# Modulated linear-attention block with feed-forward and token-shift channel mix

A Trainium2 kernel in raw Bass, and a series of changes to it. Each change is traced through the code, then its result is given.

Each engine runs its own stream, and semaphores alone order the streams. `steps(step)` runs t = 0 to 16 as a software pipeline in which sample t is in attention while samples t-1 to t-4 are in later stages, up to the normalisation in `n3` and the channel mix that reads its transpose. SBUF buffers such as `x2` rotate by sample number, and the eight PSUM banks are shared between stages. After the loop, straight-line code on the compute engines finishes samples 13, 14 and 15. The last sample is handled per chunk c, with VectorE producing `x2_end` and its normalised rows, TensorE transposing those rows, and ScalarE modulating them into `h2[1]`.

## The inputs

The reference program's inputs, by name, type and shape:

~~~text
L0_attn_x: float32 [16, 256, 128]
L0_attn_Wq: float32 [128, 128]
L0_attn_bq: float32 [128]
L0_attn_Wk: float32 [128, 128]
L0_attn_bk: float32 [128]
L0_attn_Wv: float32 [128, 128]
L0_attn_bv: float32 [128]
L0_attn_Wo: float32 [128, 128]
L0_attn_bo: float32 [128]
L0_attn_W1: float32 [128, 512]
L0_attn_b1: float32 [512]
L0_attn_W2: float32 [512, 128]
L0_attn_b2: float32 [128]
L0_attn_g1: float32 [128]
L0_attn_beta1: float32 [128]
L0_attn_g2: float32 [128]
L0_attn_beta2: float32 [128]
L0_ffn_W_r: float32 [128, 128]
L0_ffn_W_k: float32 [128, 128]
L0_ffn_W_v: float32 [128, 128]
L0_ffn_mu_r: float32 [128]
L0_ffn_mu_k: float32 [128]
L0_c: float32 [16, 128]
L0_wmod: float32 [128, 768]
~~~

## The kernel

This version passes the check below. Parts that the changes do not touch are left out, as marked.

~~~python
from contextlib import ExitStack
import numpy as np
import concourse.bass as bass
from concourse import mybir
F32 = mybir.dt.float32
BF16 = mybir.dt.bfloat16
ALU = mybir.AluOpType
ACT = mybir.ActivationFunctionType
S, L, D = 16, 256, 128
NC = L // 128
H, DH = 16, 8
FF = 4
EPS_ATTN = 1e-6
EPS_LN = 1e-5
WARM = 8
MIX_AT = 2
G1, BETA1, MU, B1, BQ, B2, G2, BETA2, BO, COLS = (S + i for i in (0, 1, 2, 4, 8, 9, 10, 11, 12, 15))
CA, CB, SA, SB, MOVE, KEEP, FIRST, SABO, KINDS = 0, 1, 2, 3, 4, 6, 8, 10, 11
G_ROW, GB_ROW, GATE_ROW = range(3)
R_W, K_W = range(2)
BV_PARTS = ((0, 2), (2, 8), (8, 16))
GM_PARTS = ((0, 2), (2, 6), (6, 11), (11, 16))
LAST = S - 1
def build(nc, a, out, scratch):
    with ExitStack() as ctx:
        def sb(name, shape, dt=F32):
            return ctx.enter_context(nc.sbuf_tensor(name, shape, dt))
        def sem(name):
            return ctx.enter_context(nc.semaphore(name))
        banks = [ctx.enter_context(nc.psum_tensor(f"bank{i}", [128, 512], F32)) for i in range(8)]
# ... lines 31 to 37 left out
        wmod = sb("wmod", [128, 6 * D])
        ident = sb("ident", [128, 128])
        ones = sb("ones", [128, 1])
        headmask = sb("headmask", [128, H, DH])
# ... lines 42 to 46 left out
        beta1_b2 = sb("beta1_b2", [128, 1])
        neg1 = sb("neg1", [128, 1])
        table_load = sb("table_load", [128, 1])
        tanh_c = sb("tanh_c", [128, S])
        silu2 = sb("silu2", [128, S])
        siluT = sb("siluT", [128, S])
        modT = sb("modT", [128, KINDS, S])
        bv_in_rows = sb("bv_in_rows", [S, D])
        gate_sign, gate_pos, gate_size, gates = (sb(n, [128, 2, S]) for n in ("gate_sign", "gate_pos", "gate_size", "gates"))
        gate_cols = sb("gate_cols", [128, 3, S])
        warm = sb("warm", [128, 128])
        mod_rows = sb("mod_rows", [S, 3, D])
        bv_rows = sb("bv_rows", [S, D])
        bias3 = sb("bias3", [3, D])
        bias_k = sb("bias_k", [3, D])
        part_mask = sb("part_mask", [3, 2])
        high = [sb(f"high{i}", [3, D], BF16) for i in range(2)]
        rest = sb("rest", [3, D])
        bias_parts = sb("bias_parts", [128, D], BF16)
        x_all = sb("x_all", [128, S * NC, D])
        bv_row = sb("bv_row", [128, S, D])
        gm_rows = sb("gm_rows", [128, S, 3, D])
        n1 = [sb(f"n1_{p}", [128, NC, D]) for p in range(2)]
        hT = [sb(f"hT{p}", [128, L]) for p in range(2)]
        exp_k = sb("exp_k", [128, NC, D])
        k_sb = sb("k_sb", [128, NC, D])
        k_pair = sb("k_pair", [128, D])
        exp_q = sb("exp_q", [128, L])
        relu_q = sb("relu_q", [128, L])
        qT = sb("qT", [128, L])
        a_sb = sb("a_sb", [128, D + 1])
        wv_mod = sb("wv_mod", [128, D])
        ksum = a_sb[:, D:D + 1]
        kv_raw = sb("kv_raw", [128, D])
        kvs = sb("kvs", [128, D + H])
        den = sb("den", [128, NC, H])
        rden = sb("rden", [128, NC, H])
        att = sb("att", [128, NC, D])
        attT = sb("attT", [128, L])
        ny = sb("ny", [128, NC, D])
        x1T = sb("x1T", [128, L])
        hid = sb("hid", [128, FF, L])
        z1 = sb("z1", [128, NC, D])
        xb = sb("xb", [128, NC, D])
        x2 = [sb(f"x2_{p}", [128, NC, D]) for p in range(3)]
        n3, n3_end = sb("n3", [128, NC, D]), sb("n3_end", [128, NC, D])
        keepT = sb("keepT", [128, 2, L])
        mixT = sb("mixT", [128, 2, L])
        tanh_r = sb("tanh_r", [128, NC, D])
        relu_k = sb("relu_k", [128, L])
        ksqT = sb("ksqT", [128, L])
        wv_gate = [sb(f"wv_gate{p}", [128, D]) for p in range(4)]
        prod = sb("prod", [128, NC, D])
        out_sb = [sb(f"out_sb{p}", [128, NC, D]) for p in range(2)]
        xb_last = sb("xb_last", [128, NC, D])
        x2_end = sb("x2_end", [128, NC, D])
        mix_now = sb("mix_now", [128, 2, D])
        mix_prev = sb("mix_prev", [128, 2, D])
        h2 = [sb(f"h2_{p}", [128, 1 + L]) for p in range(3)]
        shift_n3 = sb("shift_n3", [128, NC])
        relu_last, ksq_last = sb("relu_last", [128, L]), sb("ksq_last", [128, L])
        tanh_last, prod_last, out_last = (sb(n, [128, NC, D]) for n in ("tanh_last", "prod_last", "out_last"))
        NORMS = ("n1", "ny", "z", "n3", "end")
        stats = {n: sb(f"stats_{n}", [128, NC, 6]) for n in NORMS}
        mv = {n: sb(f"mv_{n}", [128, NC, 2]) for n in NORMS}
        vare = {n: sb(f"vare_{n}", [128, NC]) for n in NORMS}
        rstd = {n: sb(f"rstd_{n}", [128, NC]) for n in NORMS}
        x_in = [sem(f"x_in{i}") for i in range(3)]
        cols_loaded, kq_loaded = sem("cols_loaded"), sem("kq_loaded")
        wmod_loaded = [sem(f"wmod_loaded{i}") for i in range(2)]
        wvo_loaded, w12_loaded, mix_loaded = map(sem, ("wvo_loaded", "w12_loaded", "mix_loaded"))
        bv_loaded, bias_loaded, bv_stored, rows_stored = map(sem, ("bv_loaded", "bias_loaded", "bv_stored", "rows_stored"))
        bv_in = [sem(f"bv_in{i}") for i in range(len(BV_PARTS))]
        gm_in = [sem(f"gm_in{i}") for i in range(len(GM_PARTS))]
        stored = [sem(f"stored{p}") for p in range(2)]
        stored_last = [sem(f"stored_last{c}") for c in range(NC)]
        const_pool, const_dve = sem("const_pool"), sem("const_dve")
        tanh_c_ok, silu_ok = sem("tanh_c_ok"), sem("silu_ok")
        warm_ok, gates_turned, rows_ok = sem("warm_ok"), sem("gates_turned"), sem("rows_ok")
        cols_mm, bv_mm, bias_mm, b1_mm = map(sem, ("cols_mm", "bv_mm", "bias_mm", "b1_mm"))
        bq_ok, b1_ok = sem("bq_ok"), sem("b1_ok")
        parts, cols_ok, bv_ok = sem("parts"), sem("cols_ok"), sem("bv_ok")
        gate_ok, shift_cols = sem("gate_ok"), sem("shift_cols")
        (hT_mm, u_mm, x1T_mm, v_mm, k_mm, q_mm, attT_mm, w1a_mm, w1b_mm, h2T_mm, y_mm, aks_mm, z_mm, r_mm,
         kk_mm, kv_mm) = map(sem, ("hT_mm u_mm x1T_mm v_mm k_mm q_mm attT_mm w1a_mm w1b_mm h2T_mm y_mm aks_mm "
                                   "z_mm r_mm kk_mm kv_mm").split())
        (hT_ok, x1T_ok, expk_ok, expq_ok, attT_ok, hida_ok, hidb_ok, keep_ok, a_ok, tanh_ok, reluk_ok, ksq_ok) = map(
            sem, ("hT_ok x1T_ok expk_ok expq_ok attT_ok hida_ok hidb_ok keep_ok a_ok tanh_ok reluk_ok "
                 "ksq_ok").split())
        (n1_ok, ny_ok, n3_ok, k_ok, q_ok, wvm_ok, kvr_ok, den_ok, rden_ok, att_ok, z1_ok, x2_ok, mix_ok,
         prod_ok) = map(sem, ("n1_ok ny_ok n3_ok k_ok q_ok wvm_ok kvr_ok den_ok rden_ok att_ok z1_ok x2_ok mix_ok "
# ... lines 138 to 141 left out
        hid_last, vare_last, shift_ok, mixw_ok = map(sem, ("hid_last", "vare_last", "shift_ok", "mixw_ok"))
        x2_last, n3_last, z_last, h2T_last, kk_last, r_last, v_last, h2_ok, relu_last_ok, ksq_last_ok, tanh_last_ok, \
            prod_last_ok, out_last_ok = ([sem(f"{n}{c}") for c in range(NC)] for n in (
                "x2_last n3_last z_last h2T_last kk_last r_last v_last h2_ok relu_last_ok ksq_last_ok tanh_last_ok "
                "prod_last_ok out_last_ok").split())
        s16_ok, kv_ok, xb_ok, wvg_ok, out_ok, pair_ok = map(sem, "s16_ok kv_ok xb_ok wvg_ok out_ok pair_ok".split())
# ... lines 148 to 151 left out
        def chunked(bank):
            return bank[:, 0:NC * D].rearrange("p (c d) -> p c d", c=NC)
        def steps(step):
            for t in range(S + 1):
                step(t)
        def live(s):
            return 0 <= s < S
        def draining(t):
            return t >= S
        def part_of(parts, s):
            return next(i for i, (first, end) in enumerate(parts) if first <= s < end)
        def gate_tile(s):
            return wv_gate[s % 4]
        def hidden_bank(t):
            return banks[3] if draining(t) else banks[6]
        def need(eng, signal, count, most=S):
            count = min(count, most)
            if count > 0:
                eng.wait_ge(signal, count)
        block = ctx.enter_context(nc.Block())
        @block.sync
        def _(sp):
# ... lines 174 to 182 left out
            def load_bv(i):
                first, end = BV_PARTS[i]
                sp.dma_start(bv_row[:, first:end, :],
                             scratch["bv"][first:end, :].unsqueeze(0).broadcast_to([128, end - first, D])).then_inc(bv_in[i], 16)
            def load_gm(i):
                first, end = GM_PARTS[i]
                sp.dma_start(gm_rows[:, first:end, :, :],
                             scratch["rows"][first:end, :, :].unsqueeze(0).broadcast_to([128, end - first, 3, D])).then_inc(
                                 gm_in[i], 16)
            load_bv(0)
# ... lines 193 to 211 left out
        def _(act):
# ... lines 213 to 220 left out
            def mod_col(kind, s):
                return modT[:, kind, s:s + 1]
            def keep_first(s):
                nc.scalar.activation(keepT[:, :, 0:1], modT[:, FIRST:FIRST + 2, s:s + 1], ACT.Copy)
            def keep(i, s):
                nc.scalar.activation(keepT[:, i, 1:L], banks[2][:, 0:L - 1], ACT.Identity, scale=mod_col(KEEP + i, s),
                                     bias=mod_col(SB, s)).then_inc((keep_ok, keepk_ok)[i], 1)
            def step(t):
# ... lines 229 to 238 left out
                if live(t - 4):
                    need(act, mix_ok, sc)
                    need(act, h2T_mm, sc + 1)
                    if sc == 0:
                        act.wait_ge(shift_cols, 2)
# ... lines 244 to 290 left out
            def squared_relu(bank, relu, square, part, relu_signal, signal, count):
                nc.scalar.activation(relu[:, part], bank[:, part], ACT.Relu).then_inc(relu_signal, 1)
                act.wait_ge(relu_signal, count)
                nc.scalar.activation(square[:, part], relu[:, part], ACT.Square).then_inc(signal, 1)
# ... lines 295 to 299 left out
            def hidden_of_last(f):
                bank = banks[3] if f >= 2 else banks[7]
                nc.scalar.activation(hid[:, f, :], bank[:, f % 2 * L:(f % 2 + 1) * L], ACT.Relu,
                                     bias=b1_cols[:, f:f + 1]).then_inc(hid_last, 1)
            def h2_of(s, tile, signal):
                act.wait_ge(h2T_mm, s + 1)
                nc.scalar.activation(tile[:, 1:1 + L], banks[2][:, 0:L], ACT.Identity, scale=mod_col(CB, s),
                                     bias=mod_col(SB, s)).then_inc(signal, 1)
# ... lines 308 to 318 left out
            for c in range(NC):
                last = nc.scalar.activation(n3[:, c, :], x2[s14 % 3][:, c, :], ACT.Identity, scale=rstd["n3"][:, c:c + 1],
                                            bias=shift_n3[:, c:c + 1])
            last.then_inc(n3_ok, 1)
# ... lines 323 to 326 left out
            def h2_of_last(c):
                act.wait_ge(h2T_last[c], 1)
                nc.scalar.activation(h2[1][:, 1 + c * 128:1 + (c + 1) * 128], banks[(7, 3)[c]][:, 0:128], ACT.Identity,
                                     scale=mod_col(CB, LAST), bias=mod_col(SB, LAST)).then_inc(h2_ok[1], 1)
            def squared_relu_of_last(c):
                act.wait_ge(kk_last[c], 1)
                squared_relu(banks[(0, 2)[c]], relu_last, ksq_last, (c0, c1)[c], relu_last_ok[c], ksq_last_ok[c], 1)
            def tanh_of_last(c):
                act.wait_ge(r_last[c], 1)
                nc.scalar.activation(tanh_last[:, c, :], banks[(4, 1)[c]][:, c * D:(c + 1) * D], ACT.Tanh,
                                     scale=0.5).then_inc(tanh_last_ok[c], 1)
# ... lines 338 to 352 left out
        def _(pool):
            nc.gpsimd.memset(ident[:, :], 0.0).then_inc(const_pool, 1)
            nc.gpsimd.memset(headmask[:, :, :], 1.0).then_inc(const_pool, 1)
            pool.wait_ge(const_pool, 2)
            nc.gpsimd.affine_select(out=ident[:, :], in_=ident[:, :], compare_op=ALU.not_equal, fill=1.0, base=0,
                                    pattern=[[-1, 128]], channel_multiplier=1).then_inc(const_pool, 1)
            nc.gpsimd.affine_select(out=headmask[:, :, :], in_=headmask[:, :, :], compare_op=ALU.is_ge, fill=0.0,
# ... lines 360 to 365 left out
            def norm_scale(name, count):
                need(pool, mv_ok[name], count)
                nc.gpsimd.tensor_tensor(vare[name][:, :], mv[name][:, :, 1], eps[:, :], ALU.add).then_inc(vare_ok[name], 1)
                need(pool, vare_ok[name], count)
                nc.gpsimd.tensor_tensor(rstd[name][:, :], vare[name][:, :], power[:, :], ALU.pow).then_inc(rstd_ok[name], 1)
            norm_scale("n1", 1)
            def gate_weights(s):
                need(pool, v_mm, s - 3)
                pool.wait_ge(gm_in[part_of(GM_PARTS, s)], 16)
                nc.gpsimd.tensor_tensor(gate_tile(s)[:, :], wvT, gm_rows[:, s, GATE_ROW, :], ALU.mult).then_inc(wvg_ok, 1)
            def x_plus_shift(s, tile):
                pool.wait_ge(gm_in[part_of(GM_PARTS, s)], 16)
                nc.gpsimd.tensor_tensor(tile[:, :, :], x_all[:, NC * s:NC * (s + 1), :],
                                        gm_rows[:, s, GB_ROW:GB_ROW + 1, :].broadcast_to([128, NC, D]),
                                        ALU.add).then_inc(xb_ok, 1)
            def take_out(s):
                need(pool, stored[s % 2], 16 * (s // 2), 16 * S)
                need(pool, prod_ok, s + 1)
                nc.gpsimd.tensor_tensor(out_sb[s % 2][:, :, :], x2[s % 3][:, :, :], prod[:, :, :], ALU.add).then_inc(out_ok, 1)
            def step(t):
# ... lines 386 to 398 left out
                    pool.wait_ge(cols_loaded, 16)
                    nc.gpsimd.tensor_tensor(mix_now[:, :, :], mix_w[:, 0:2, :],
                                            cols[:, MU:MU + 2].unsqueeze(2).broadcast_to([128, 2, D]),
                                            ALU.mult).then_inc(mixw_ok, 1)
                    pool.wait_ge(mixw_ok, 1)
                    nc.gpsimd.tensor_tensor(mix_prev[:, :, :], mix_w[:, 0:2, :], mix_now[:, :, :],
                                            ALU.subtract).then_inc(mixw_ok, 1)
                    for i in range(3):
                        nc.gpsimd.memset(h2[i][:, 0:1], 0.0).then_inc(mixw_ok, 1)
                y_first = t == S
                if y_first:
                    norm_scale("ny", sb_ + 1)
                if live(t - 3):
                    norm_scale("n3", sp_ + 1)
                if live(t):
                    need(pool, a_ok, sa + 1)
                    nc.gpsimd.tensor_tensor(kvs[:, D:D + H], headmask[:, :, 0], ksum.broadcast_to([128, H]),
                                            ALU.mult).then_inc(s16_ok, 1)
                if live(t - 1) and not y_first:
                    norm_scale("ny", sb_ + 1)
                if live(t):
                    need(pool, kvr_ok, sa + 1)
                    nc.gpsimd.tensor_tensor(kvs[:, 0:D], kv_raw[:, :], headmask[:, :, :].rearrange("p h d -> p (h d)"),
                                            ALU.mult).then_inc(kv_ok, 1)
                if live(t - 2):
                    need(pool, x2_ok, sd)
                    x_plus_shift(sd, xb)
                    if t < S:
                        norm_scale("z", sd + 1)
                    else:
                        x_plus_shift(LAST, xb_last)
                        gate_weights(LAST - 2)
                        tail_scale("z", slice(0, NC), 1)
                        gate_weights(LAST - 1)
                        gate_weights(LAST)
                if live(t - 4):
                    take_out(sc)
            def tail_scale(name, part, count):
                pool.wait_ge(vare_last, count)
                nc.gpsimd.tensor_tensor(rstd[name][:, part], vare[name][:, part], power[:, part],
                                        ALU.pow).then_inc(rstd_ok[name], 1)
            steps(step)
            first, second = slice(0, 1), slice(1, 2)
            tail_scale("z", first, 2)
            tail_scale("n3", slice(0, NC), 3)
            tail_scale("end", first, 4)
            tail_scale("z", second, 5)
            tail_scale("end", second, 6)
            take_out(LAST - 2)
            take_out(LAST - 1)
        @block.vector
        def _(dve):
            nc.vector.memset(warm[:, :], 1.0).then_inc(warm_ok, 1)
            nc.vector.memset(ones[:, :], 1.0).then_inc(const_dve, 1)
            nc.vector.memset(neg1[:, :], -1.0).then_inc(const_dve, 1)
            nc.vector.memset(ones3[:, :], 0.0).then_inc(const_dve, 1)
            nc.vector.memset(eps[:, :], EPS_LN).then_inc(const_dve, 1)
            nc.vector.memset(power[:, :], -0.5).then_inc(const_dve, 1)
            nc.vector.memset(bias_parts[:, :], 0.0).then_inc(const_dve, 1)
            dve.wait_ge(const_dve, 6)
            nc.vector.memset(ones3[0:3, :], 1.0).then_inc(const_dve, 1)
            def norm_stats(name, source):
                for c in range(NC):
                    ins = nc.vector.bn_stats(stats[name][:, c, :], source(c))
                ins.then_inc(stats_ok[name], 1)
            def norm_mv(name, count=None):
                if count is not None:
                    dve.wait_ge(const_dve, 1)
                    need(dve, stats_ok[name], count)
                for c in range(NC):
                    ins = nc.vector.bn_aggr(mv[name][:, c, :], stats[name][:, c, :])
                ins.then_inc(mv_ok[name], 1)
            def normalise(name, dest, source, count, signal):
                need(dve, rstd_ok[name], count)
                for c in range(NC):
                    last = nc.vector.tensor_scalar(dest[:, c, :], source(c), mv[name][:, c, 0:1], rstd[name][:, c:c + 1],
                                                   ALU.subtract, ALU.mult)
                last.then_inc(signal, 1)
            def gate_columns():
                raw = banks[2][:, 2 * S:4 * S].rearrange("p (k s) -> p k s", k=2)
                nc.vector.tensor_scalar(gate_sign[:, :, :], raw, 0.0, 2.0, ALU.is_ge, ALU.mult)
                nc.vector.tensor_scalar(gate_pos[:, :, :], raw, 0.25, None, ALU.max).then_inc(gate_ok, 1)
                dve.wait_ge(gate_ok, 1)
                nc.vector.scalar_tensor_tensor(gate_size[:, :, :], raw, -1.0, gate_pos[:, :, :], ALU.mult,
                                               ALU.max).then_inc(gate_ok, 1)
                dve.wait_ge(gate_ok, 2)
                nc.vector.scalar_tensor_tensor(gates[:, :, :], gate_sign[:, :, :], -1.0, gate_size[:, :, :], ALU.add,
                                               ALU.mult).then_inc(gate_ok, 1)
                dve.wait_ge(gate_ok, 3)
                nc.vector.tensor_scalar(gate_cols[:, G_ROW, :], gates[:, 0, :], cols[:, G2:G2 + 1], None, ALU.mult)
                nc.vector.tensor_scalar(gate_cols[:, GB_ROW, :], gates[:, 0, :], cols[:, BETA2:BETA2 + 1], None, ALU.mult)
                nc.vector.tensor_scalar(gate_cols[:, GATE_ROW, :], gates[:, 1, :], 0.5, None, ALU.mult).then_inc(gate_ok, 1)
            def x_chunk(t):
                return lambda c: x_all[:, NC * t + c, :]
# ... lines 493 to 499 left out
            dve.wait_ge(const_pool, 3)
            nc.vector.tensor_scalar(part_mask[:, 0:1], ident[0:3, 0:1], 1.0, None, ALU.subtract)
            nc.vector.tensor_scalar(part_mask[:, 1:2], ident[0:3, 2:3], -1.0, None, ALU.mult).then_inc(parts, 1)
            nc.vector.tensor_tensor(beta1_b2[:, :], cols[:, BETA1:BETA1 + 1], cols[:, B2:B2 + 1], ALU.add)
            dve.wait_ge(cols_mm, 1)
# ... lines 505 to 525 left out
            def second_columns():
                dve.wait_ge(cols_mm, 2)
                nc.vector.tensor_scalar(modT[:, CB, :], banks[2][:, 0:S], 1.0, None, ALU.add)
                nc.vector.tensor_copy(modT[:, SB, :], banks[2][:, S:2 * S]).then_inc(cols_ok, 1)
            def shift_columns():
                dve.wait_ge(cols_ok, 2)
                for i in range(2):
                    mu = cols[:, MU + i:MU + i + 1]
                    nc.vector.tensor_scalar(modT[:, FIRST + i, :], modT[:, SB, :], mu, None, ALU.mult)
                    last = nc.vector.tensor_scalar(modT[:, MOVE + i, :], modT[:, CB, :], mu, None, ALU.mult)
                last.then_inc(shift_cols, 1)
                dve.wait_ge(shift_cols, 1)
                nc.vector.tensor_tensor(modT[:, KEEP:KEEP + 2, :], modT[:, CB:CB + 1, :].broadcast_to([128, 2, S]),
                                        modT[:, MOVE:MOVE + 2, :], ALU.subtract).then_inc(shift_cols, 1)
            def take_n3(t):
                sp_ = t - 3
                need(dve, h2T_mm, sp_)
                normalise("n3", n3, lambda c: x2[(t - 3) % 3][:, c, :], sp_ + 1, n3_ok)
            def centred(s):
                z = chunked(banks[6])
                need(dve, mv_ok["z"], s + 1)
                dve.wait_ge(gm_in[part_of(GM_PARTS, s)], 16)
                for c in range(NC):
                    last = nc.vector.scalar_tensor_tensor(z1[:, c, :], z[:, c, :], mv["z"][:, c, 0:1],
                                                          gm_rows[:, s, G_ROW, :], ALU.subtract, ALU.mult)
                last.then_inc(z1_ok, 1)
            def middle(s):
                need(dve, xb_ok, s + 1)
                need(dve, out_ok, s - 2)
                need(dve, z1_ok, s + 1)
                need(dve, rstd_ok["z"], s + 1)
                for c in range(NC):
                    last = nc.vector.scalar_tensor_tensor(x2[s % 3][:, c, :], z1[:, c, :], rstd["z"][:, c:c + 1],
                                                          xb[:, c, :], ALU.mult, ALU.add)
                last.then_inc(x2_ok, 1)
# ... lines 561 to 570 left out
            def gated(s):
                need(dve, tanh_ok, s + 1)
                need(dve, v_mm, s + 1)
                need(dve, out_ok, s)
                nc.vector.scalar_tensor_tensor(prod[:, :, :], tanh_r[:, :, :], 1.0, chunked(banks[5]), ALU.add,
                                               ALU.mult).then_inc(prod_ok, 1)
            def mix_half(i, s):
                need(dve, (keep_ok, keepk_ok)[i], s + 1)
                nc.vector.scalar_tensor_tensor(mixT[:, i, :], banks[2][:, 0:L], modT[:, MOVE + i, s:s + 1],
                                               keepT[:, i, :], ALU.mult, ALU.add).then_inc((mix_ok, mixk_ok)[i], 1)
            def step(t):
# ... lines 582 to 587 left out
                def q_elu():
                    need(dve, expq_ok, sa + 1)
                    nc.vector.scalar_tensor_tensor(qT[:, :], exp_q[:, :], 1.0, relu_q[:, :], ALU.min,
                                                   ALU.add).then_inc(q_ok, 1)
                def attention():
                    need(dve, rden_ok, sb_ + 1)
                    for c in range(NC):
                        last = nc.vector.tensor_tensor(att[:, c, :].rearrange("p (h d) -> p h d", h=H),
                                                       u[:, c, 0:D].rearrange("p (h d) -> p h d", h=H),
                                                       rden[:, c, :].unsqueeze(2).broadcast_to([128, H, DH]), ALU.mult)
                    last.then_inc(att_ok, 1)
                y_first = t == S
                def y_stats():
                    need(dve, y_mm, sb_ + 1)
                    norm_stats("ny", lambda c: y[:, c, :])
                def next_n1():
                    need(dve, aks_mm, sa)
                    normalise("n1", n1[(t + 1) % 2], x_chunk(t + 1), sa + 2, n1_ok)
# ... lines 606 to 631 left out
                if live(t - 3):
# ... lines 633 to 636 left out
                    need(dve, x2_ok, sp_ + 1)
                    norm_stats("n3", lambda c: x2_p[:, c, :])
                if t == 1:
                    second_columns()
# ... lines 641 to 644 left out
                if live(t - 3):
                    norm_mv("n3", sp_ + 1)
                if t < 3:
                    q_elu()
# ... lines 649 to 663 left out
                    take_n3(t)
                if live(t):
                    need(dve, a_ok, sa + 1)
                    need(dve, bv_in[part_of(BV_PARTS, sa)], 16, 16)
                    need(dve, kv_mm, sa + 1)
                    nc.vector.scalar_tensor_tensor(kv_raw[:, :], bv_row[:, sa, :], ksum, banks[3][:, 0:D],
                                                   ALU.mult, ALU.add).then_inc(kvr_ok, 1)
                if live(t - 1) and not y_first:
                    normalise("ny", ny, lambda c: y[:, c, :], sb_ + 1, ny_ok)
                if t == 1:
                    dve.wait_ge(b1_mm, 1)
                    nc.vector.tensor_tensor(b1_cols[:, :], cols[:, B1:B1 + FF], banks[6][:, 0:FF], ALU.subtract).then_inc(b1_ok, 1)
                    shift_columns()
            steps(step)
            s13, s14 = LAST - 2, LAST - 1
            def stats_of(name, source, c):
                nc.vector.bn_stats(stats[name][:, c, :], source).then_inc(stats_ok[name], 1)
            def mv_of(name, c, count):
                dve.wait_ge(stats_ok[name], count)
                nc.vector.bn_aggr(mv[name][:, c, :], stats[name][:, c, :]).then_inc(mv_ok[name], 1)
            def vare_of(name, part, count):
                dve.wait_ge(mv_ok[name], count)
                nc.vector.tensor_scalar(vare[name][:, part], mv[name][:, part, 1], EPS_LN, None, ALU.add).then_inc(vare_last, 1)
            def z_of_last(c):
                return banks[(6, 1)[c]][:, c * D:(c + 1) * D]
            def z_norm_of_last(c):
                dve.wait_ge(z_last[c], 1)
                stats_of("z", z_of_last(c), c)
                mv_of("z", c, S + c)
                vare_of("z", slice(c, c + 1), S + c)
            def centred_last(c):
                nc.vector.scalar_tensor_tensor(z1[:, c, :], z_of_last(c), mv["z"][:, c, 0:1], gm_rows[:, LAST, G_ROW, :],
                                               ALU.subtract, ALU.mult).then_inc(z1_ok, 1)
            def middle_last(c):
                dve.wait_ge(xb_ok, S)
                dve.wait_ge(z1_ok, S + c)
                dve.wait_ge(rstd_ok["z"], S + c)
                nc.vector.scalar_tensor_tensor(x2_end[:, c, :], z1[:, c, :], rstd["z"][:, c:c + 1], xb_last[:, c, :],
                                               ALU.mult, ALU.add).then_inc(x2_last[c], 1)
            def n3_norm_of_last(c):
                dve.wait_ge(x2_last[c], 1)
                stats_of("end", x2_end[:, c, :], c)
                mv_of("end", c, 1 + c)
                vare_of("end", slice(c, c + 1), 1 + c)
            def n3_of_last(c):
                dve.wait_ge(rstd_ok["end"], 1 + c)
                nc.vector.tensor_scalar(n3_end[:, c, :], x2_end[:, c, :], mv["end"][:, c, 0:1], rstd["end"][:, c:c + 1],
                                        ALU.subtract, ALU.mult).then_inc(n3_last[c], 1)
            def gated_last(c):
                dve.wait_ge(tanh_last_ok[c], 1)
                dve.wait_ge(v_last[c], 1)
                nc.vector.scalar_tensor_tensor(prod_last[:, c, :], tanh_last[:, c, :], 1.0,
                                               banks[(5, 6)[c]][:, c * D:(c + 1) * D], ALU.add,
                                               ALU.mult).then_inc(prod_last_ok[c], 1)
            def out_of_last(c):
                dve.wait_ge(prod_last_ok[c], 1)
                nc.vector.tensor_tensor(out_last[:, c, :], x2_end[:, c, :], prod_last[:, c, :],
                                        ALU.add).then_inc(out_last_ok[c], 1)
            z = chunked(banks[6])
            dve.wait_ge(z_mm, LAST)
            norm_stats("z", lambda c: z[:, c, :])
            norm_mv("z", LAST)
            vare_of("z", slice(0, NC), LAST)
            centred(s14)
            middle(s14)
            z_norm_of_last(0)
            centred_last(0)
            dve.wait_ge(x2_ok, LAST)
            norm_stats("n3", lambda c: x2[s14 % 3][:, c, :])
            middle_last(0)
            norm_mv("n3", LAST)
            vare_of("n3", slice(0, NC), LAST)
            n3_norm_of_last(0)
            dve.wait_ge(rstd_ok["n3"], LAST)
            nc.vector.scalar_tensor_tensor(shift_n3[:, :], mv["n3"][:, :, 0], -1.0, rstd["n3"][:, :], ALU.mult,
                                           ALU.mult).then_inc(shift_ok, 1)
            z_norm_of_last(1)
            centred_last(1)
            n3_of_last(0)
            middle_last(1)
            n3_norm_of_last(1)
            gated(s13)
            n3_of_last(1)
            gated(s14)
            gated_last(0)
            out_of_last(0)
            gated_last(1)
            out_of_last(1)
        @block.tensor
        def _(pe):
            pe.wait_ge(warm_ok, 1)
            def keep_warm(count):
                for _ in range(count):
                    nc.tensor.matmul(banks[7][:, 0:128], warm[:, :], warm[:, :], start=True, stop=True)
            keep_warm(WARM)
            def modulation_columns(bank, chunks):
                for i, chunk in enumerate(chunks):
                    last = nc.tensor.matmul(bank[:, i * S:(i + 1) * S], wmod[:, chunk * D:(chunk + 1) * D], siluT[:, :],
                                            start=True, stop=True)
                last.then_inc(cols_mm, 1)
# ... lines 764 to 771 left out
            def second_modulation():
                pe.wait_ge(wmod_loaded[1], 16)
                modulation_columns(banks[2], (4, 3, 2, 5))
            def turn_gates():
                pe.wait_ge(gate_ok, 4)
                for i in range(3):
                    last = nc.tensor.transpose(banks[2][0:S, (1 + i) * D:(2 + i) * D], gate_cols[:, i, :], ident[:, :])
                last.then_inc(gates_turned, 1)
            def hidden_bias():
                pe.wait_ge(w12_loaded, 16)
                for f in range(FF):
                    last = nc.tensor.matmul(banks[6][:, f:f + 1], w1[:, f * 128:(f + 1) * 128], cols[:, B2:B2 + 1],
                                            start=True, stop=True)
                last.then_inc(b1_mm, 1)
            def bv_product():
                pe.wait_ge(cols_ok, 1)
                pe.wait_ge(wvo_loaded, 16)
                nc.tensor.matmul(banks[3][0:S, 0:D], modT[:, SA, :], wv, start=True, stop=True).then_inc(bv_mm, 1)
            def transpose_in(bank, tile, signal):
                for c in range(NC):
                    last = nc.tensor.transpose(bank[:, c * 128:(c + 1) * 128], tile[:, c, :], ident[:, :])
                last.then_inc(signal, 1)
            def residual_into(bank, tileT, c):
                return nc.tensor.matmul(bank[:, c * D:(c + 1) * D], tileT[:, c * 128:(c + 1) * 128], ident[:, :],
                                        start=(c == 0), stop=False, is_transpose=True)
            def feed_forward_out(f0, f1):
                for f in range(f0, f1):
                    for c in range(NC):
                        last = nc.tensor.matmul(banks[6][:, c * D:(c + 1) * D], hid[:, f, c * 128:(c + 1) * 128], w2[:, f, :],
                                                start=False, stop=(f == FF - 1 and c == NC - 1))
                return last
            def n3_transposes(t):
                sc = t - 4
                need(pe, n3_ok, sc + 1)
                need(pe, mix_ok, sc)
                transpose_in(banks[2], n3, h2T_mm)
            def mix_products(t):
                sc = t - 4
# ... lines 810 to 823 left out
                def hidden_product(f):
                    bank = hidden_bank(t) if f >= 2 else banks[7]
                    return nc.tensor.matmul(bank[:, f % 2 * L:(f % 2 + 1) * L], w1[:, f * 128:(f + 1) * 128], x1T[:, :],
                                            start=True, stop=True)
# ... lines 828 to 948 left out
            steps(step)
            s13, s14 = LAST - 2, LAST - 1
            def tokens(c):
                return slice(c * 128, (c + 1) * 128)
            def hidden_of_last(f):
                bank = banks[3] if f >= 2 else banks[7]
                return nc.tensor.matmul(bank[:, f % 2 * L:(f % 2 + 1) * L], w1[:, f * 128:(f + 1) * 128], x1T[:, :],
                                        start=True, stop=True)
            pe.wait_ge(x1T_ok, S)
            hidden_of_last(0)
            hidden_of_last(1).then_inc(w1a_mm, 1)
            n3_transposes(s13 + 4)
            pe.wait_ge(hidb_ok, LAST)
            hidden_of_last(2)
            hidden_of_last(3).then_inc(w1b_mm, 1)
            pe.wait_ge(z1_ok, LAST)
            for c in range(NC):
                dest = banks[(6, 1)[c]][:, c * D:(c + 1) * D]
                nc.tensor.matmul(dest, x1T[:, tokens(c)], ident[:, :], start=True, stop=False, is_transpose=True)
                for f in range(FF):
                    if c == 0:
                        pe.wait_ge(hid_last, f + 1)
                    last = nc.tensor.matmul(dest, hid[:, f, tokens(c)], w2[:, f, :], start=False, stop=(f == FF - 1))
                last.then_inc(z_last[c], 1)
            def value_product(s):
                pe.wait_ge(ksq_ok, s + 1)
                pe.wait_ge(wvg_ok, s + 1)
                pe.wait_ge(prod_ok, s)
                for c in range(NC):
                    last = nc.tensor.matmul(banks[5][:, c * D:(c + 1) * D], ksqT[:, tokens(c)], gate_tile(s)[:, :],
                                            start=True, stop=True)
                last.then_inc(v_mm, 1)
            def key_product(bank, tile, first, count):
                nc.tensor.matmul(bank[:, first:first + count], mix_now[:, K_W, :], tile[:, 1 + first:1 + first + count],
                                 start=True, stop=False)
                return nc.tensor.matmul(bank[:, first:first + count], mix_prev[:, K_W, :], tile[:, first:first + count],
                                        start=False, stop=True)
            def receptance_product(bank, tile, c):
                nc.tensor.matmul(bank[:, c * D:(c + 1) * D], tile[:, 1 + c * 128:1 + (c + 1) * 128], mix_now[:, R_W, :],
                                 start=True, stop=False)
                return nc.tensor.matmul(bank[:, c * D:(c + 1) * D], tile[:, tokens(c)], mix_prev[:, R_W, :], start=False,
                                        stop=True)
            def transpose_last(c):
                pe.wait_ge(n3_last[c], 1)
                pe.wait_ge(hid_last, FF)
                nc.tensor.transpose(banks[(7, 3)[c]][:, 0:128], n3_end[:, c, :], ident[:, :]).then_inc(h2T_last[c], 1)
            def key_last(c):
                pe.wait_ge(h2_ok[1], c + 1)
                if c == 0:
                    pe.wait_ge(reluk_ok, LAST)
                else:
                    pe.wait_ge(h2_ok[0], 1)
                key_product(banks[(0, 2)[c]], h2[1], c * 128, 128).then_inc(kk_last[c], 1)
            def receptance_last(c):
                if c == 0:
                    pe.wait_ge(tanh_ok, LAST)
                else:
                    pe.wait_ge(z1_ok, S + 1)
                receptance_product(banks[(4, 1)[c]], h2[1], c).then_inc(r_last[c], 1)
            def value_last(c):
                pe.wait_ge(ksq_last_ok[c], 1)
                pe.wait_ge(wvg_ok, S)
                if c == 0:
                    pe.wait_ge(prod_ok, LAST)
                nc.tensor.matmul(banks[(5, 6)[c]][:, c * D:(c + 1) * D], ksq_last[:, tokens(c)], gate_tile(LAST)[:, :],
                                 start=True, stop=True).then_inc(v_last[c], 1)
            pe.wait_ge(h2_13_ok, 1)
            pe.wait_ge(mixw_ok, 5)
            pe.wait_ge(reluk_ok, s13)
            key_product(banks[0], h2[2], 0, L).then_inc(kk_mm, 1)
            pe.wait_ge(tanh_ok, s13)
            for c in range(NC):
                last = receptance_product(banks[4], h2[2], c)
            last.then_inc(r_mm, 1)
            pe.wait_ge(n3_ok, LAST)
            transpose_in(banks[2], n3, h2T_mm)
            value_product(s13)
            transpose_last(0)
            pe.wait_ge(h2_ok[0], 1)
            pe.wait_ge(reluk_ok, s13 + 1)
            key_product(banks[0], h2[0], 0, L).then_inc(kk_mm, 1)
            key_last(0)
            pe.wait_ge(tanh_ok, s13 + 1)
            for c in range(NC):
                last = receptance_product(banks[4], h2[0], c)
            last.then_inc(r_mm, 1)
            transpose_last(1)
            value_product(s14)
            receptance_last(0)
            key_last(1)
            value_last(0)
            receptance_last(1)
            value_last(1)
def kernel(**inputs):
# ... lines 1043 to 1062 left out
    for name, arr in laid_out.items():
        arr = np.ascontiguousarray(arr)
        arrays[f"in_{name}"] = arr
        aps[name] = nc.dram_tensor(f"in_{name}", arr.shape, mybir.dt.from_np(arr.dtype), kind="ExternalInput").ap()
    out = nc.dram_tensor("out", (S, L, D), F32, kind="ExternalOutput").ap()
    scratch = {"bv": nc.dram_tensor("bv_rows_dram", (S, D), F32, kind="Internal").ap(),
               "rows": nc.dram_tensor("mod_rows_dram", (S, 3, D), F32, kind="Internal").ap()}
# ... lines 1070 to 1073 left out
~~~

## The check

Each version is built for the chip and then run in the instruction-level simulator with its race detector on. The run must end, and the outputs must be finite and agree with the reference within bounds. A version can fail by a data race (a PSUM bank conflict among them), a semaphore race, a deadlock, NaN or inf, wrong values, a read of memory that it has not written, or a refusal by the build. The simulator fills memory that was never written with NaN and refuses most reads of bytes that still belong to an earlier tile.

## Change 1, to the kernel above

~~~diff
--- before.py
+++ after.py
@@ -89,7 +89,7 @@
         z1 = sb("z1", [128, NC, D])
         xb = sb("xb", [128, NC, D])
         x2 = [sb(f"x2_{p}", [128, NC, D]) for p in range(3)]
-        n3, n3_end = sb("n3", [128, NC, D]), sb("n3_end", [128, NC, D])
+        n3 = sb("n3", [128, NC, D])
         keepT = sb("keepT", [128, 2, L])
         mixT = sb("mixT", [128, 2, L])
         tanh_r = sb("tanh_r", [128, NC, D])
@@ -706,8 +706,9 @@
                 mv_of("end", c, 1 + c)
                 vare_of("end", slice(c, c + 1), 1 + c)
             def n3_of_last(c):
+                dve.wait_ge(h2T_mm, S - 1)
                 dve.wait_ge(rstd_ok["end"], 1 + c)
-                nc.vector.tensor_scalar(n3_end[:, c, :], x2_end[:, c, :], mv["end"][:, c, 0:1], rstd["end"][:, c:c + 1],
+                nc.vector.tensor_scalar(n3[:, c, :], x2_end[:, c, :], mv["end"][:, c, 0:1], rstd["end"][:, c:c + 1],
                                         ALU.subtract, ALU.mult).then_inc(n3_last[c], 1)
             def gated_last(c):
                 dve.wait_ge(tanh_last_ok[c], 1)
@@ -991,7 +992,7 @@
             def transpose_last(c):
                 pe.wait_ge(n3_last[c], 1)
                 pe.wait_ge(hid_last, FF)
-                nc.tensor.transpose(banks[(7, 3)[c]][:, 0:128], n3_end[:, c, :], ident[:, :]).then_inc(h2T_last[c], 1)
+                nc.tensor.transpose(banks[(7, 3)[c]][:, 0:128], n3[:, c, :], ident[:, :]).then_inc(h2T_last[c], 1)
             def key_last(c):
                 pe.wait_ge(h2_ok[1], c + 1)
                 if c == 0:
~~~

The change drops the `n3_end` buffer: `n3_of_last` now writes `n3` after a new wait on `h2T_mm`, and `transpose_last` reads `n3`. Two things are to be checked: whether `h2T_mm` at `S - 1` means that every earlier transpose has finished reading `n3`, and whether that count is reached without any engine needing work that the vector engine does only after `n3_of_last(0)`.

`h2_of` waits for `h2T_mm` at `s + 1`, because each `transpose_in(banks[2], n3, h2T_mm)` adds one per sample. The call after `pe.wait_ge(n3_ok, LAST)` handles sample 14 and makes the count 15, which is `S - 1`. The Trainium skill's TensorE page states that matmuls complete in program order, so 15 covers both chunks of every earlier transpose. Through `n3_ok` at 15 it also covers ScalarE's write of sample 14.

`n3_of_last(0)` follows `z_norm_of_last(1)`, so TensorE has already signalled `z_last[1]`. Before the fifteenth transpose TensorE still waits for `h2_13_ok`, `mixw_ok` 5, `reluk_ok` 13, `tanh_ok` 13 and `n3_ok` 15. The first four concern sample 13's transposes, issued before `z_last`, Pool's step `MIX_AT`, and sample 12.

ScalarE's loop behind `n3_ok` 15 reads `x2[s14 % 3]`, `rstd["n3"]` and `shift_n3`, whose VectorE work all precedes `n3_of_last(0)`. `h2_of_last`, which depends on `n3_last`, is defined only after that loop. No circle forms, and `transpose_last(c)` reads `n3` behind `n3_last[c]`.

Verdict: it passes the check.

Result: the version passed the check.

## Change 2, to the kernel above

~~~diff
--- before.py
+++ after.py
@@ -991,7 +991,7 @@
             def transpose_last(c):
                 pe.wait_ge(n3_last[c], 1)
                 pe.wait_ge(hid_last, FF)
-                nc.tensor.transpose(banks[(7, 3)[c]][:, 0:128], n3_end[:, c, :], ident[:, :]).then_inc(h2T_last[c], 1)
+                nc.tensor.transpose(banks[(7, 3)[c]][:, 0:128], n3[:, c, :], ident[:, :]).then_inc(h2T_last[c], 1)
             def key_last(c):
                 pe.wait_ge(h2_ok[1], c + 1)
                 if c == 0:
~~~

The change makes `transpose_last` read `n3` in place of `n3_end`, and leaves `n3_of_last` as it was. Two things are to be checked: whether `n3[:, c, :]` holds the last sample's normalised rows when `transpose_last(c)` reads it, and whether the wait on `n3_last[c]` orders that read after the write that produces those rows.

ScalarE's loop writes `n3[:, c, :]` from `x2[s14 % 3][:, c, :]` with `s14` = 14, and raises `n3_ok` to 15. `n3_of_last` writes the rows made from `x2_end` into `n3_end[:, c, :]`, and VectorE's tail after `steps(step)` writes nothing into `n3`. TensorE passes `pe.wait_ge(n3_ok, LAST)`, transposes sample 14 into `banks[2]`, and later reaches `transpose_last(0)`. At that point `n3` still holds sample 14 in both chunks.

`pe.wait_ge(n3_last[c], 1)` answers the increment attached to the write of `n3_end`. It orders the transpose after a buffer that the transpose no longer reads. The read of `n3` itself is ordered by `n3_ok` at 15, so there is no race, only the wrong rows.

`h2_of_last` applies `mod_col(CB, LAST)` and `mod_col(SB, LAST)` to sample 14's rows and fills `h2[1]`. `key_last` and `receptance_last` multiply that tile, so `prod_last` belongs to the wrong tokens. `out_of_last` adds it to a correct `x2_end`, and sample 15 of the output has wrong values.

Verdict: it gives wrong values.

Result: the version gave wrong values.

~~~text
output 0 (16, 256, 128): relative error 3.238e-01 (under 2e-2 is asked for); farthest at (15, 38, 80): -17.642221450805664 for 78.09154510498047
~~~

## Change 3, on top of change 1

~~~diff
--- before.py
+++ after.py
@@ -441,9 +441,9 @@
             first, second = slice(0, 1), slice(1, 2)
             tail_scale("z", first, 2)
             tail_scale("n3", slice(0, NC), 3)
-            tail_scale("end", first, 4)
+            tail_scale("n3", first, 4)
             tail_scale("z", second, 5)
-            tail_scale("end", second, 6)
+            tail_scale("n3", second, 6)
             take_out(LAST - 2)
             take_out(LAST - 1)
         @block.vector
~~~

The change passes `"n3"` in place of `"end"` to the two `tail_scale` calls with counts 4 and 6. Two things are to be checked: whether `rstd_ok["end"]` still reaches the counts that `n3_of_last` waits for, and whether each write of `rstd["n3"]` is ordered against the reads of it for sample `s14`.

`n3_of_last(c)` waits for `rstd_ok["end"]` at `1 + c`, so at 1 and 2. `tail_scale` increments `rstd_ok[name]`, and the calls with counts 4 and 6 supplied those two increments. Both now raise `rstd_ok["n3"]`, so `n3_of_last(0)` would wait for ever. That wait lies further on in VectorE's stream than the increment of `vare_last` to 4, which matters at the second place.

`tail_scale("n3", slice(0, NC), 3)` writes both columns of `rstd["n3"]`, and `tail_scale("n3", first, 4)` then writes column 0 again. The second call waits only for `vare_last` at 4, which `n3_norm_of_last(0)` raises. VectorE reaches that increment before `dve.wait_ge(rstd_ok["n3"], LAST)`. The last Pool result it has waited for by then is `rstd_ok["z"]` at 16, in `middle_last(0)`, from the call with count 2.

Nothing therefore tells Pool that its write at count 3 has finished. The Trainium skill's GPSIMD page says that completion does not hold back the next Pool instruction. The second write of `rstd["n3"]` races with the first. It stores the same numbers from an unchanged `vare["n3"]`, so the overlap alone would not harm a chip, but the missing `"end"` signal would hang it.

Verdict: it fails with a data race.

Result: the version failed with a data race.

~~~text
RaceCondition: Single-core race (core 0)
WRITE(rstd_n3) without proper synchronization with prior op WRITE(rstd_n3) which is Pool instruction #232, but this WRITE is only synchronized with Pool instructions through #231.
Prior Instruction I-1204 :  PL TensorTensor wait:S[vare_last]>=3 out=[dt.float32@rstd_n3_set:[[2, 128], [1, 2]]] in=[dt.float32@vare_n3_set:[[2, 128], [1, 2]], dt.float32@power_set:[[2, 128], [1, 2]]] op=AluOpType.pow  update:S[rstd_ok_n3]++1
Current Instruction I-1206 :  PL TensorTensor wait:S[vare_last]>=4 out=[dt.float32@rstd_n3_set:[[2, 128], [1, 1]]] in=[dt.float32@vare_n3_set:[[2, 128], [1, 1]], dt.float32@power_set:[[2, 128], [1, 1]]] op=AluOpType.pow  update:S[rstd_ok_n3]++1
~~~
